# A change to a kernel

A Trainium2 kernel in raw Bass. Each change is traced through the code before it is run; then its result is given, and at the end why.

## The inputs

From the reference program:

~~~python
kernel_name = 'mk_gps_d1_gnn_r32_6f88d7'
~~~

The reference program's inputs, by name, type and shape:

~~~text
x: float32 [625, 256]
src: int32 [20625]
dst: int32 [20625]
edge_attr_64: float32 [20625, 64]
L0_gnn_Wn: float32 [3, 256, 256]
L0_gnn_bn: float32 [3, 256]
L0_gnn_We: float32 [3, 64, 256]
L0_gnn_be: float32 [3, 256]
L0_gnn_Wc: float32 [3, 512, 256]
L0_gnn_bc: float32 [3, 256]
L0_gnn_gamma: float32 [3, 256]
L0_gnn_beta: float32 [3, 256]
L0_mix_t: float32 [4]
L0_mix_w_qkv: float32 [256, 384]
L0_mix_mem_kv: float32 [2, 4, 32, 4]
L0_mix_w_out: float32 [128, 256]
L0_mix_b_out: float32 [256]
L0_mix_g_out: float32 [256]
L0_mix_g_pre: float32 [256]
L0_ffn_w1s: float32 [255, 256]
L0_ffn_b1s: float32 [255]
L0_ffn_w2s: float32 [255, 256, 256]
L0_ffn_b2s: float32 [255, 256]
~~~

## The kernel

This version passes the check below. Parts that the changes do not touch are left out, as marked.

~~~python
import numpy as np
import concourse.bass as bass
from concourse import mybir
from contextlib import ExitStack
F32 = mybir.dt.float32
BF16 = mybir.dt.bfloat16
F16 = mybir.dt.float16
I32 = mybir.dt.int32
ALU = mybir.AluOpType
ACT = mybir.ActivationFunctionType
AX = mybir.AxisListType
N = 625
D = 256
TP = 128
NT = 5
R = NT * TP
LAST = N - 4 * TP
DE = 64
EC = DE + 3
FULL = 2048
SPARE = R - N
EP = 125
EB = 2 * EP
NB = 83
EG = 6
NG = -(-NB // EG)
HR = 6
ED = 3
WX = 22
JX = WX * NT
BD = 512 // NT
E_TAIL = 6 * 512 + (N - 6 * BD) * NT
NL = 3
H, DH, MEM = 4, 32, 4
HID = H * DH
LEVELS = 8
NODES = 2 ** LEVELS - 1
LEAVES = 2 ** (LEVELS - 1)
WIN = 64
NW = 10
RING = 68
PAIRS = RING // 2
EARLY = 25
NS = 16
HEAD = 8
NLHS = 5
SUM_BANKS = (0, 1, 2, 3, 5, 6)
NSEC = 4
RU = 12
EPS_LN = 1e-5
EPS_NORM = 1e-12
SORTED = range(1, LEVELS)
ORDER = (6, 3, 1, 4, 7, 2, 5)
PLACE = {l: t for t, l in enumerate(ORDER)}
FIXED = {l: [n for n in range(2 ** l) if n < HEAD or n % 2] for l in SORTED}
MOVED = {l: 2 ** l - len(FIXED[l]) for l in SORTED}
UNITS = {l: MOVED[l] + NW - 1 for l in SORTED}
BASE = {l: sum(UNITS[m] for m in ORDER[:PLACE[l]]) for l in SORTED}
BASE2 = {l: sum(len(FIXED[m]) for m in ORDER[:PLACE[l]]) for l in SORTED}
PAIR0 = {l: sum(2 ** (m - 1) for m in ORDER[:PLACE[l]]) for l in SORTED}
U = sum(UNITS.values())
U2 = sum(len(f) for f in FIXED.values())
COLS = {l: slice(BASE[l], BASE[l] + UNITS[l]) for l in SORTED}
HALF = ((0, 512), (512, R))
LG_AT = ((5, 0), (5, NODES), (6, 0), (6, NODES), (7, 0))
B2_AT = tuple([(1, k) for k in range(2, 9)] + [(2, k) for k in range(4, 7)])
UPPER = [(l, k) for l in ORDER for k in range(UNITS[l]) if k < len(FIXED[l]) or (l, k) in B2_AT]
UP = {lk: n for n, lk in enumerate(UPPER)}
UP_FIXED = [UP[l, k] for l in ORDER for k in range(len(FIXED[l]))]
Z2_AT = ((4, 0), (7, 0), (5, 0), (4, D), (7, D))
TOP_V = (NW - 1) * WIN * 1025
TOP_PE = (RING - 1) * 4096 + (NW - 1) * D
class Chain:
    def __init__(self, eng, sem):
        self.eng, self.sem, self.n = eng, sem, 0
    def __call__(self, ins):
        ins.then_inc(self.sem, 1)
        self.n += 1
    def wait(self):
        self.eng.wait_ge(self.sem, self.n)
STEP_E = round(EB * N / ((NB - 0.5) * EB) * 2 ** 13)
SHIFT_E = 16
BASE_E = STEP_E // 2 - (WX - 1) * 2 ** 12 + SHIFT_E * 2 ** 13
def first_column(b):
    return max(0, min(N - WX, (b * STEP_E + BASE_E >> 13) - SHIFT_E))
def pieces(c0, c1, step):
    cuts = [c0] + [c for c in range(step, N, step) if c0 < c < c1] + [c1]
    return list(zip(cuts[:-1], cuts[1:]))
def rows(i):
    return TP if i < NT - 1 else LAST
def graph_layer(nc, x, src, dst, edge, Wn, bn, We, be, Wc, bc, gamma, beta, w_qkv, mem_kv, w_out, b_out, g_out,
                g_pre, w1s, b1s, w2s, b2s, out):
    ctx = ExitStack()
    with ctx:
        def sem(name):
            return ctx.enter_context(nc.semaphore(name))
        def sb(name, shape, dt=F32):
            return ctx.enter_context(nc.sbuf_tensor(name, shape, dt))
        def part(region, at, p, *dims):
            n = int(np.prod(dims))
            names = "abcd"[:len(dims)]
            flat = region[0:p, at:at + n]
            if len(dims) == 1:
                return flat
            return flat.rearrange(f"p ({' '.join(names)}) -> p {' '.join(names)}", **dict(zip(names, dims)))
        def part16(region, at, p, dt, *dims):
            n = int(np.prod(dims))
            names = "abcd"[:len(dims)]
            flat = region[0:p, at:at + n // 2].bitcast(dt)
            if len(dims) == 1:
                return flat
            return flat.rearrange(f"p ({' '.join(names)}) -> p {' '.join(names)}", **dict(zip(names, dims)))
        reg = sb("reg", [128, 25768 + 14232])
        xin = part(reg, 25768 + 12824, 128, NT, D)
        acc = sb("acc", [128, NT, D])
        vecT = sb("vecT", [128, 2, 13])
        vec_b = part(reg, 25768 + 11800, 128, 4 * D)
        gamma_b, beta_b, bout_b, gout_b = (vec_b[:, v * D:(v + 1) * D] for v in range(4))
        b1_b = sb("b1_b", [128, NODES])
        w1T = sb("w1T", [128, 2, 256])
        b2t = sb("b2t", [128, 2, D])
        w_root = sb("w_root", [128, 2, D])
        ident = sb("ident", [128, 128])
        ones = sb("ones", [128, 128])
        ones_b = sb("ones_b", [128, 128], BF16)
        zeros_b = sb("zeros_b", [128, 512], BF16)
# ... lines 127 to 134 left out
        w0_i = sb("w0_i", [NB, 2], I32)
        w0 = sb("w0", [NB, 2])
        lim = sb("lim", [NB, 2])
        tw = sb("tw", [NB, 3])
        tab_any = sb("tab_any", [1, 1], I32)
        anyf = sb("anyf", [1, 1])
        idxT = sb("idxT", [EP, 3, NB, 2])
        idxH = sb("idxH", [EP, 3, NB, 2], F16)
        baseT = sb("baseT", [EP, NB])
        stats = sb("stats", [128, NT, 6])
        mv = sb("mv", [128, NT, 2])
        rv = sb("rv", [128, 2, NT])
        rstd = sb("rstd", [128, NT])
        shares = sb("shares", [128, NT])
        epsc = sb("epsc", [128, NT])
# ... lines 150 to 166 left out
        reg_q = reg[:, 25768:]
# ... lines 168 to 196 left out
        z2_0 = part(reg_r, 21648, 128, NT, D)
        rest_0 = part(reg_r, 18576, 128, NT, D)
        parts_0 = [part16(reg_r, 23848 + 640 * q, 128, BF16, NT, D) for q in range(3)]
# ... lines 200 to 213 left out
        AT = part16(reg_q, 7680, 128, F16, NT, R)
# ... lines 215 to 220 left out
        ET = part(reg_q, 10880, 128, R)
# ... lines 222 to 226 left out
        leafb = path[:, :, LEAVES:2 * LEAVES]
        gw = part(reg_q, 2560, 128, NT, 256)
        side = part16(reg_q, 5120, 128, BF16, NT, 256, 2)
        onpath = part(reg_q, 5720, 128, NT, 256)
        xp = part16(reg_q, 7000, 128, BF16, 3, NT, D)
        Pm = part16(reg_q, 8920, 128, BF16, NT, R)
        root = part(reg_q, 10520, 128, NT, D)
        Gw = part(reg_w, 4420, NW - 1, LEAVES)
        cmp = part16(reg_w, 4550, NW - 1, BF16, 2, U)
        pre_i = reg_w[0:1, 4720:4720 + LEAVES].bitcast(I32)
        below_f = part(reg_m, 1024, 128, 128)
        sel = part16(reg_q, 13080, 3 * LEVELS, BF16, LEVELS, 128)
        first = part(reg_q, 13592, 1, U)
# ... lines 240 to 252 left out
        acc2 = part(reg_w, 2880, 128, NW * D // 2)
        second = part(reg_w, 4160, 128, NSEC, D // 2)
        os_ = part(reg_q, 7680, 128, NT, D)
        ps = ctx.enter_context(nc.psum_tensor("ps", [128, 8, 512], F32))
# ... lines 257 to 269 left out
        MADE = {n: i + 1 for i, n in enumerate((
# ... lines 271 to 280 left out
        P_ATT = {n: i + 1 for i, n in enumerate(("mkv", "kT", "kmax", "context", "sums", "qT", "values"))}
# ... lines 282 to 286 left out
        E_main, E_ready, p_c, c_ready, at_ready, at_ready_s, ET_ones, hc_ready = (sem(n) for n in (
            "E_main", "E_ready", "p_c", "c_ready", "at_ready", "at_ready_s", "ET_ones", "hc_ready"))
        AT_V = {b: n + 1 for n, b in enumerate((4, 6))}
        AT_S = {b: n + 1 for n, b in enumerate((0, 1, 2, 3, 5))}
        l_z2, l_z2e, l_y, l_r, l_sq, l_xh, l_t, l_hT = (sem(n) for n in (
            "l_z2", "l_z2e", "l_y", "l_r", "l_sq", "l_xh", "l_t", "l_hT"))
        l_hi, l_mid, l_lo = sem("l_hi"), sem("l_mid"), sem("l_lo")
        def y_of(l, i):
            return l * NT + i + 1 + l
        def hi_of(l, i):
            return 2 + (l - 1) * (NT + 1) + i
        def rest_of(l, i):
            return NT + 2 + (l - 1) * NT + i
        def mid_of(l, i):
            return 2 + (l - 1) * NT + i
        g_y, x1_ready = sem("g_y"), sem("x1_ready")
        x_cut, x_rest = sem("x_cut"), sem("x_rest")
        p_lg, v_side, s_abs, s_gw, path_ready, g_gw, p_root, s_root, g_acc = (sem(n) for n in (
            "p_lg", "v_side", "s_abs", "s_gw", "path_ready", "g_gw", "p_root", "s_root", "g_acc"))
        p_cnt, v_cnt, p_pre, v_pre, p_rk, v_rank, v_Pm, p_gwT, s_gwT = (sem(n) for n in (
            "p_cnt", "v_cnt", "p_pre", "v_pre", "p_rk", "v_rank", "v_Pm", "p_gwT", "s_gwT"))
        colp_ready, tabs_u, pool_tabs, below_ready = (sem(n) for n in ("colp_ready", "tabs_u", "pool_tabs", "below_ready"))
        TABS = {n: i + 1 for i, n in enumerate(("steps", "nodes", "addresses"))}
        p_sort, s_sort, p_rows, s_rows, p_spread, spread_read = (sem(n) for n in (
            "p_sort", "s_sort", "p_rows", "s_rows", "p_spread", "spread_read"))
# ... lines 312 to 314 left out
        def loads_of(p):
            return (in_ring[p % NS], 16 * (p // NS + 1))
        def level_of(p):
            return [l for l in ORDER if PAIR0[l] <= p][-1]
        def last_step(p):
            l = level_of(p)
            if MOVED[l] == 0:
                return BASE[l] + UNITS[l]
            return BASE[l] + max(p - PAIR0[l] + 6, HEAD + 1)
        def blocks(g):
            return range(g * EG, min((g + 1) * EG, NB))
        def registers(ap, engine, top):
            _, values = nc.values_load_multi_w_load_instructions(
                ap, engines=[engine], min_val=0, max_val=top,
                skip_runtime_bounds_check_because="tables of columns that are clamped where they are made")
            return values
        def within(value, top):
            return nc.s_assert_within(value, 0, top,
                                      skip_runtime_bounds_check_because="fields of packed tables, clamped where they are made")
        block = ctx.enter_context(nc.Block())
        def edge_group(e, g):
            to, sem_ = raw[:, g % ED, :].rearrange("p (b c) -> p b c", b=EG), in_ed[g % ED]
            n = len(blocks(g)) - (g == NG - 1)
            frm = edge[g * EG * EB:(g * EG + n) * EB, :].rearrange("(b p c) f -> p b (c f)", p=EP, c=2)
            e.dma_start(to[0:112, 0:n, :], frm[0:112]).then_inc(sem_, 16)
            e.dma_start(to[112:EP, 0:n, :], frm[112:EP]).then_inc(sem_, 16)
            if g == NG - 1:
                last = edge[(NB - 1) * EB:(NB - 1) * EB + EP, :]
                e.dma_start(to[0:63, n, 0:DE], last[0:EP:2]).then_inc(sem_, 16)
                e.dma_start(to[63:EP, n, 0:DE], last[1:EP:2]).then_inc(sem_, 16)
        def groups_to(d):
            return max(b for b in range(NB) if first_column(b) < d) // EG + 1
        def bank_full(e, b):
            if b < 5:
                e.wait_ge(edge_done, groups_to((b + 1) * BD))
            else:
                e.wait_ge(edges_end, 1)
        def raw_loaded(g):
            return (in_ed[g % ED], 32 * (g // ED + 1) + (32 if g == NG - 1 else 0))
        def at_bank(b):
            d0, d1 = b * BD, min((b + 1) * BD, N)
            return (AT[:, :, d0:d1].rearrange("p t d -> p d t"),
                    ps[:, b, 0:(d1 - d0) * NT].rearrange("p (d t) -> p d t", t=NT))
        @block.sync
        def _(e):
            for i in (1, 3):
                e.dma_start(xin[:, i, :], x[i * TP:(i + 1) * TP, :]).then_inc(in_x[i], 16)
            e.dma_start(vrow[12:13, :], g_pre.unsqueeze(0)).then_inc(in_vec, 16)
            for r, v in enumerate((bn, be, gamma, beta)):
                e.dma_start(vrow[3 * r:3 * r + 3, :], v).then_inc(in_vec, 16)
# ... lines 365 to 368 left out
            for j, v in ends:
                e.dma_start(idxi[80:NB - 1, j, :], v[80 * EB:(NB - 1) * EB].rearrange("(g e) -> g e", e=EB)
                            ).then_inc(in_idx, 16)
                for h in range(2):
                    cut = (NB - 1) * EB
                    e.dma_start(idxi[NB - 1:NB, j, h * EP:(h + 1) * EP], v[cut:cut + EP].unsqueeze(0)).then_inc(in_idx, 16)
            for l in range(NL):
                e.dma_start(wn[:, :, l, :], Wn[l].rearrange("(k p) d -> p k d", p=128)).then_inc(in_wn[l], 16)
                e.dma_start(wc[:, :, l, :], Wc[l].rearrange("(k p) d -> p k d", p=128)).then_inc(in_wc[l], 16)
                if l == 0:
                    e.wait_ge(made, MADE["rhs"])
                    e.dma_start(rhs_aug[EC - 1:EC, :, :], bc.unsqueeze(0)).then_inc(in_bc, 16)
                    e.dma_start(mkv[:, :, :], mem_kv.rearrange("s h d m -> (h d) s m")).then_inc(in_mkv, 16)
            for g in range(NL):
# ... lines 383 to 400 left out
            def pair(p):
                l = level_of(p)
                n0 = 2 ** l - 1 + 2 * (p - PAIR0[l])
                e.dma_start(ring[:, p % PAIRS, :].rearrange("p (n c) -> p n c", n=2),
                            w2s[n0:n0 + 2].rearrange("n (p k) d -> p n (k d)", p=128)
                            ).then_inc(in_ring[p % NS], 16)
            e.wait_ge(edges_end, 1)
            e.wait_ge(s_w1T, 1)
            for p in range((NODES - 1) // 2):
                if p == 23:
                    e.wait_ge(l_y, NT)
                if p == EARLY:
                    e.wait_ge(v_rank, 1)
                    e.wait_ge(x_rest, 4)
                    e.wait_ge(g_gw, 1)
                    e.wait_ge(s_root, NT)
                if p == EARLY + 5:
                    e.wait_ge(colp_ready, 1)
# ... lines 419 to 427 left out
            e.wait_ge(added, UP[B2_AT[-1]] + 1)
            e.dma_start(out[0:4 * TP, :].rearrange("(t p) d -> p t d", p=TP), acc[:, 0:NT - 1, :]).then_inc(s_acc, 16)
            e.dma_start(out[4 * TP:4 * TP + 112, :], acc[0:112, NT - 1, :]).then_inc(s_acc, 16)
            e.dma_start(out[4 * TP + 112:N, :], acc[112:LAST, NT - 1, :]).then_inc(s_acc, 16)
            e.wait_ge(s_acc, 48)
            e.wait_ge(s_out, 16 * NT)
        @block.gpsimd
        def _(e):
# ... lines 436 to 440 left out
            e.affine_select(out=ident[:, :], in_=ident[:, :], compare_op=ALU.not_equal, fill=1.0, base=0,
                            pattern=[[-1, 128]], channel_multiplier=1).then_inc(made, 1)
            e.memset(zeros_b[:, :], 0.0).then_inc(made, 1)
            e.memset(ones[:, :], 1.0).then_inc(made, 1)
            c(e.memset(lhs_e, 0.0))
# ... lines 446 to 495 left out
            e.wait_ge(ET_ones, 1)
            e.memset(AT[:, :, N:R], 0.0).then_inc(ET_ones, 1)
            e.wait_ge(acc_ready, 1)
            e.wait_ge(hc_ready, NT)
# ... lines 500 to 531 left out
            for q, parts in enumerate((slice(0, NT - 1), slice(NT - 1, NT))):
                e.wait_ge(x_cut, q + 1)
                e.tensor_tensor(rest[:, parts, :], xf[:, parts, :], xp[:, 0, parts, :], ALU.subtract).then_inc(x_rest, 1)
            e.wait_ge(path_ready, 1)
            for q, parts in enumerate((slice(0, NT - 1), slice(NT - 1, NT))):
                e.wait_ge(x_cut, q + 3)
                e.wait_ge(x_rest, q + 1)
                e.tensor_tensor(xp[:, 2, parts, :], rest[:, parts, :], xp[:, 1, parts, :], ALU.subtract).then_inc(x_rest, 1)
            e.wait_ge(s_gw, 1)
            e.tensor_tensor(onpath[:, :, 0:NODES], gw[:, :, 0:NODES], path[:, :, 1:NODES + 1], ALU.mult).then_inc(g_gw, 1)
            e.wait_ge(v_Pm, NT)
            for i in range(NT):
                e.wait_ge(s_root, i + 1)
                e.tensor_tensor(acc[:, i, :], acc[:, i, :], root[:, i, :], ALU.add).then_inc(g_acc, 1)
            c(e.memset(acc2, 0.0))
            e.wait_ge(tabs_u, TABS["addresses"])
            c.wait()
            for n, (l, k) in enumerate(UPPER):
                u = BASE[l] + k
                if k < len(FIXED[l]) and k % RU == 0:
                    offs = registers(tab_v[0:1, u:u + min(RU, len(FIXED[l]) - k)], mybir.EngineType.Pool, TOP_V)
                e.wait_ge(cleared, n + 1)
                if n >= 1:
                    e.wait_ge(added, n)
                if k < len(FIXED[l]):
                    to = acc2[:, bass.ds(within(offs[k % RU] >> 10, (NW - 1) * WIN) * (D // 2 // WIN), D // 2)]
                    e.tensor_tensor(to, to, second[:, (BASE2[l] + k) % NSEC, :], ALU.add).then_inc(added, 1)
                else:
                    i, half = divmod(B2_AT.index((l, k)), 2)
                    to = acc[half * WIN:(half + 1) * WIN, i, :]
                    e.tensor_tensor(to, to, consts[half * WIN:(half + 1) * WIN, :], ALU.add).then_inc(added, 1)
            e.wait_ge(tokens, 1)
            e.wait_ge(s_acc, 48)
            for j in range(NT):
                e.wait_ge(os_ready, 4 * (j // 2 + 1))
# ... lines 567 to 569 left out
        def _(e):
# ... lines 571 to 576 left out
            def features(g):
                if g == 0:
                    e.wait_ge(made, MADE["er_ones"])
                e.wait_ge(*raw_loaded(g))
                n = 2 * len(blocks(g)) - (g == NG - 1)
                e.copy(er[:, 2 * g * EG:2 * g * EG + n, 0:DE],
                       raw[:, g % ED, 0:n * DE].rearrange("p (n f) -> p n f", f=DE)).then_inc(er_ready, 1)
            def wn_T(l):
                e.wait_ge(p_wnT, l + 1)
                e.copy(WnT[:, l % 2, :, :], ps[:, 5, :].rearrange("p (f k) -> p f k", f=2)).then_inc(s_wnT, 1)
            def raug(l):
                e.wait_ge(p_raug, l + 1)
                e.copy(rhs_aug[0:66, l, :], ps[0:66, 6, 0:D]).then_inc(s_raug, 1)
            def w12(l):
                for k in range(2):
                    e.wait_ge(p_w12, 2 * l + k + 1)
                    e.copy(W12[:, k, l, :], ps[:, 4 + 3 * k, :]).then_inc(s_w12, 1)
            def z2_first(i):
                e.wait_ge(l_z2, i + 1)
                e.copy(z2_0[:, i, :], ps[:, Z2_AT[i][0], Z2_AT[i][1]:Z2_AT[i][1] + D]).then_inc(l_z2e, 1)
            e.wait_ge(made, MADE["ones"])
            c(e.activation(small[:, 0:1], ones[:, 0:1], ACT.Sqrt))
# ... lines 599 to 603 left out
            def token_T(i):
                e.wait_ge(p_xnT, i + 1)
                e.copy(hT[:, :, i * TP:(i + 1) * TP],
                       ps[:, 2 + i % 2, 0:2 * TP].rearrange("p (k t) -> p k t", k=2)).then_inc(s_hT, 1)
            def attend(i):
                e.wait_ge(p_qkv, i + 1)
                e.activation(qkv[:, i, :], ps[:, i % 2, 0:3 * HID], ACT.Copy,
                             scale=small[:, 24 + i:25 + i]).then_inc(s_qkv, 1)
# ... lines 612 to 629 left out
            e.wait_ge(tabs_e, 1)
            e.copy(baseT[:, :], ps[0:EP, 3, 2 * NB:3 * NB]).then_inc(idx_S, 1)
            features(0)
            w12(0)
# ... lines 634 to 648 left out
            e.wait_ge(p_w1T, 1)
            e.copy(w1T[:, :, 0:NODES], ps[:, 5, :].rearrange("p (k n) -> p k n", k=2)[:, :, 0:NODES]).then_inc(s_w1T, 1)
            e.wait_ge(p_att, P_ATT["qT"])
            c(e.copy(qT[:, 0:4 * TP], ps[:, 3, :]))
            e.copy(qT[:, 4 * TP:], ps[:, 6, 0:TP]).then_inc(s_qT, 1)
            for i in range(3):
                z2_first(i)
            features(4)
            for i in range(3, NT):
                z2_first(i)
            for i in range(NT):
                e.wait_ge(v_mo, i + 1)
                e.activation(sq[:, i, :], acc[:, i, :], ACT.Square,
                             accum_out=small[:, 1300 + i:1301 + i]).then_inc(s_sq, 1)
            e.wait_ge(s_sq, NT)
            e.activation(small[:, 1300:1300 + NT], small[:, 1300:1300 + NT], ACT.Sqrt).then_inc(s_sq, 1)
            e.copy(parts_0[0], z2_0).then_inc(l_hi, 1)
            def at_part(b):
                at_to, at_frm = at_bank(b)
                bank_full(e, b)
                e.copy(at_to, at_frm).then_inc(at_ready_s, 1)
            for g in range(5, NG):
                features(g)
                if g == 7:
                    e.wait_ge(l_z2e, NT + 1)
                    e.copy(parts_0[1], rest_0).then_inc(l_mid, 1)
                if g == 10:
                    at_part(0)
                if g == 12:
                    at_part(1)
            at_part(2)
            at_part(3)
# ... lines 681 to 683 left out
            def c_part(n):
                c0, c1 = HALF[n]
                e.wait_ge(p_c, n + 1)
                e.copy(c_row[:, c0:c1], ps[:, 7, 0:c1 - c0]).then_inc(c_ready, 1)
# ... lines 688 to 690 left out
            for l in range(NL):
                if l > 0:
                    def z2_mid(i):
                        e.wait_ge(l_z2e, rest_of(l, i))
                        e.copy(z2[1][:, i, :], z2_rest[:, i % 3, :]).then_inc(l_mid, 1)
                    for i in range(NT):
                        e.wait_ge(l_z2, l * NT + i + 1)
                        e.copy(z2[0][:, i, :], ps[:, i, 0:D]).then_inc(l_hi, 1)
                        if i >= 1:
                            z2_mid(i - 1)
                    z2_mid(NT - 1)
                    e.wait_ge(l_y, y_of(l, -1))
                    e.copy(rhs_aug[96:128, l, :], ps[96:128, NT - 1, 0:D]).then_inc(l_hi, 1)
                def relu(i):
                    e.wait_ge(l_t, l * NT + i + 1)
                    for k in range(2):
                        ins = e.activation(hT[:, k, i * TP:(i + 1) * TP], ps[:, 5 + i % 3, k * TP:(k + 1) * TP], ACT.Relu,
                                           bias=vecT[:, k, 9 + l:10 + l], scale=vecT[:, k, 6 + l:7 + l])
                        if k == 0:
                            c(ins)
                        else:
                            ins.then_inc(l_hT, 1)
# ... lines 713 to 720 left out
            def cut(q, n, frm):
                i0, i1 = (0, NT - 1, NT)[n:n + 2]
                e.copy(xp[:, q, i0:i1, :], frm[:, i0:i1, :]).then_inc(x_cut, 1)
            e.wait_ge(l_r, NL * NT + 1)
            e.activation(rstd[:, 0:NT - 1], rv[:, 1, 0:NT - 1], ACT.Sqrt).then_inc(l_sq, 1)
            def x_T(i):
                e.wait_ge(p_xnT, NT + i + 1)
                e.copy(hT[:, :, i * TP:(i + 1) * TP],
                       ps[:, i, 0:2 * TP].rearrange("p (k t) -> p k t", k=2)).then_inc(s_hT, 1)
# ... lines 730 to 744 left out
            cut(1, 1, rest)
            e.wait_ge(v_side, 2)
            c(e.activation(gw[:, 0:4, 0:NODES].rearrange("p (b t) n -> p b t n", b=2), lg_pairs, ACT.Abs))
            e.activation(gw[:, 4, 0:NODES], ps[:, 7, 0:NODES], ACT.Abs).then_inc(s_abs, 1)
            c.wait()
            e.wait_ge(s_abs, 1)
            e.activation(gw[:, :, 0:NODES], gw[:, :, 0:NODES], ACT.Gelu).then_inc(s_gw, 1)
            e.wait_ge(s_gw, 1)
            e.wait_ge(p_root, 1)
            for i in range(NT):
                e.activation(root[:, i, :], ps[:, i, D:2 * D], ACT.Copy, scale=gw[:, i, 0:1]).then_inc(s_root, 1)
            def sorted_tokens(m):
                k, (c0, c1) = m // 2, HALF[m % 2]
                e.wait_ge(p_sort, m + 1)
                e.copy(xsT[:, k, c0:c1], ps[:, m, 0:c1 - c0]).then_inc(s_sort, 1)
            sorted_tokens(0)
            sorted_tokens(1)
            e.wait_ge(p_rows, 1)
# ... lines 763 to 765 left out
                e.wait_ge(p_spread, n + 1)
                e.copy(nleaf[:, c0:c1], ps[:, (4, 7)[n], 0:c1 - c0]).then_inc(spread_read, 1)
            sorted_tokens(2)
            sorted_tokens(3)
            e.wait_ge(p_tok, 1)
            e.copy(tokp[:, :, :].rearrange("p t q -> p (t q)"), ps[:, 4, 0:2 * NT]).then_inc(s_tok, 1)
            e.wait_ge(g_acc, NT)
            for i in range(NT):
                e.wait_ge(p_gwT, i + 1)
                c(e.copy(gwT[:, 0, i * TP:(i + 1) * TP], ps[:, (7, 2)[i % 2], 0:TP]))
                e.copy(gwT[0:127, 1, i * TP:(i + 1) * TP], ps[0:127, (7, 2)[i % 2], TP:2 * TP]).then_inc(s_gwT, 1)
            for n, (l, k) in enumerate(UPPER):
                e.wait_ge(used2, n + 1)
# ... lines 779 to 791 left out
        def _(e):
# ... lines 793 to 807 left out
            def normal(i):
                e.tensor_scalar(acc[:, i, :], xin[:, i, :], mv[:, i, 0:1], rstd[:, i:i + 1], ALU.subtract,
                                ALU.mult).then_inc(xn_ready, 1)
# ... lines 811 to 854 left out
            e.wait_ge(xn_ready, NT)
            e.tensor_tensor(xin[:, :, :], xin[:, :, :], acc[:, :, :], ALU.add).then_inc(v_xx, 1)
            e.wait_ge(p_idx, 1)
            e.tensor_copy(idxH[:, :, :, :].rearrange("p j b q -> p j q b"),
# ... lines 859 to 861 left out
            e.tensor_copy(tab_any[:, :], anyf[:, :]).then_inc(tabs_e, 1)
            def edge_hots(g):
                if g == 0:
                    e.wait_ge(idx_T, 1)
                    e.wait_ge(made, MADE["iota"])
                if g >= HR:
                    e.wait_ge(edge_done, g - HR + 1)
                b, n = g * EG, len(blocks(g))
                s0 = g % HR * EG
                def pairs(to, w, j):
                    e_keys = idxH[:, j, b:b + n, :].unsqueeze(2).broadcast_to([EP, n, w, 2])
                    return e.tensor_tensor(to, iota2[0:EP, 0:w, :].unsqueeze(1).broadcast_to([EP, n, w, 2]), e_keys,
                                           ALU.is_equal)
                pairs(jhot[:, s0:s0 + n, :, :], JX, 1)
                keys = idxH[:, 2, b:b + n, :].rearrange("p b q -> p (b q)")
                e.tensor_tensor(dhot[:, 2 * s0:2 * (s0 + n), :], iota[0:EP, 0:WX].unsqueeze(1).broadcast_to([EP, 2 * n, WX]),
                                keys.unsqueeze(2).broadcast_to([EP, 2 * n, WX]), ALU.is_equal)
                ins = pairs(bhot[:, s0:s0 + n, :, :], 128, 0)
                ins.then_inc(hots, 1)
# ... lines 881 to 901 left out
            c.wait()
            e.tensor_tensor(qv, qv, qb, ALU.subtract).then_inc(v_sub, 1)
            e.wait_ge(p_att, P_ATT["kmax"])
            e.wait_ge(v_mkv, 1)
            e.tensor_tensor(small[0:MEM, 200:200 + HID], mkvT[:, 0, :], ps[0:MEM, 3, 384:384 + HID],
                            ALU.subtract).then_inc(v_sub, 1)
            Ek = qkv[:, :, HID:2 * HID]
            e.tensor_tensor(Ek, Ek, ps[:, 3, 384:384 + HID].unsqueeze(1).broadcast_to([128, NT, HID]),
                            ALU.subtract).then_inc(v_sub, 1)
            edge_hots(2)
            e.wait_ge(s_exp, 1)
# ... lines 913 to 927 left out
            e.wait_ge(v_xx, 1)
            for i in range(NT):
                e.wait_ge(p_mo, i + 1)
                e.tensor_tensor(acc[:, i, :], ps[:, i % 2, 0:D], bout_b[:, :], ALU.add).then_inc(v_mo, 1)
            for g in range(5, HR):
                edge_hots(g)
            ss2 = small[:, 1300:1300 + NT]
            e.wait_ge(s_sq, NT + 1)
            c(e.tensor_scalar(ss2, ss2, EPS_NORM, float(1.0 / np.sqrt(D)), ALU.max, ALU.mult))
            c.wait()
            c(e.reciprocal(ss2, ss2))
            c.wait()
            for i in range(NT):
                c(e.scalar_tensor_tensor(out=acc[:, i, :], in0=acc[:, i, :], scalar=ss2[:, i:i + 1], in1=gout_b[:, :],
                                         op0=ALU.mult, op1=ALU.mult))
            c.wait()
            e.tensor_tensor(acc[:, :, :], acc[:, :, :], xin[:, :, :], ALU.add).then_inc(acc_ready, 1)
            for g in range(HR, NG):
                edge_hots(g)
                if g == HR:
                    e.wait_ge(l_hi, 1)
                    e.tensor_tensor(rest_0, z2_0, parts_0[0], ALU.subtract).then_inc(l_z2e, 1)
                if g == HR + 2:
                    e.wait_ge(l_mid, 1)
                    e.tensor_tensor(parts_0[2], rest_0, parts_0[1], ALU.subtract).then_inc(l_lo, 1)
            def at_part(b):
                at_to, at_frm = at_bank(b)
                bank_full(e, b)
                e.tensor_copy(at_to, at_frm).then_inc(at_ready, 1)
            e.wait_ge(s_sq, NT)
            at_part(4)
            (again,) = registers(tab_any[0:1, 0:1], mybir.EngineType.DVE, 1)
            with e.If(again > 0):
                e.wait_ge(edge_done, NG)
                w = Chain(e, w_keys)
                e.wait_ge(idx_S, 1)
# ... lines 964 to 1024 left out
                w.wait()
                e.tensor_copy(AT[:, :, N:R], picks[:, :, 128 - SPARE:128]).then_inc(w_hot, 1)
                e.wait_ge(edges_end, 1)
                w(e.tensor_copy(ET[96:128, 0:512], ps[96:128, 0, :]))
# ... lines 1029 to 1040 left out
            def times_share(i):
                tile = slice(i * TP, (i + 1) * TP)
                e.tensor_tensor(hTc[:, :, tile], hT[:, :, tile], c_row[:, tile].unsqueeze(1).broadcast_to([128, 2, TP]),
                                ALU.mult).then_inc(hc_ready, 1)
# ... lines 1045 to 1069 left out
            def tile_end(i):
                e.wait_ge(g_y, i + 1)
                e.scalar_tensor_tensor(out=acc[:, i, :], in0=y[:, i, :], scalar=0.0, in1=acc[:, i, :], op0=ALU.max,
                                       op1=ALU.add).then_inc(x1_ready, 1)
                e.wait_ge(x1_ready, i + 1)
                c(e.bn_stats(stats[:, i, :], acc[:, i, :]))
            def z2_less(l, i):
                if i >= 3:
                    e.wait_ge(l_lo, mid_of(l, i - 3))
                e.wait_ge(l_hi, hi_of(l, i))
                e.tensor_tensor(z2_rest[:, i % 3, :], ps[:, i, 0:D], z2[0][:, i, :], ALU.subtract).then_inc(l_z2e, 1)
            def z2_low(l, i):
                e.wait_ge(l_mid, mid_of(l, i))
                e.tensor_tensor(z2[2][:, i, :], z2_rest[:, i % 3, :], z2[1][:, i, :], ALU.subtract).then_inc(l_lo, 1)
            for l in range(NL - 1):
# ... lines 1085 to 1091 left out
            def norm_end(i0, i1):
                c.wait()
                for i in range(i0, i1):
                    c(e.bn_aggr(mv[:, i, :], stats[:, i, :]))
                c.wait()
                c(e.tensor_scalar(rv[:, 0, i0:i1], mv[:, i0:i1, 1], EPS_LN, None, ALU.add))
                c.wait()
                e.reciprocal(rv[:, 1, i0:i1], rv[:, 0, i0:i1]).then_inc(l_r, 1)
                e.wait_ge(l_sq, NL * NT + (1 if i0 == 0 else 2))
                for i in range(i0, i1):
                    e.tensor_scalar(xf[:, i, :], acc[:, i, :], mv[:, i, 0:1], rstd[:, i:i + 1], ALU.subtract,
                                    ALU.mult).then_inc(xn_ready, 1)
# ... lines 1104 to 1207 left out
            def level_rows(t, n):
                c0, c1 = HALF[n]
                if n == 0:
                    if t > 1:
                        e.wait_ge(lhs_full, BASE[ORDER[t - 1]])
                        e.wait_ge(lhs2_full, BASE2[ORDER[t - 1]])
                    c(e.tensor_scalar(nrow[:, t % 2 * R:(t % 2 + 1) * R], nleaf, LEVELS - 1 - ORDER[t], None,
                                      ALU.logical_shift_right))
                e.wait_ge(p_spread, 2 * t + n + 3)
                e.tensor_tensor(xs[t % 2][:, :, c0:c1], xsT[:, :, c0:c1],
                                ps[:, 5 + n if t == 0 else 7, 0:c1 - c0].unsqueeze(1).broadcast_to([128, 2, c1 - c0]),
                                ALU.mult).then_inc(spread_read, 1)
            def masked(to, t, off, node):
                nodes = nrow[:, t % 2 * R:(t % 2 + 1) * R]
                return e.scalar_tensor_tensor(out=to, in0=nodes[:, bass.ds(off, WIN)].unsqueeze(1).broadcast_to([128, 2, WIN]),
                                              scalar=node, in1=xs[t % 2][:, :, bass.ds(off, WIN)], op0=ALU.is_equal,
                                              op1=ALU.mult)
# ... lines 1225 to 1264 left out
        def _(e):
            def mm(to, lhsT, rhs, start, stop):
                return e.matmul(to, lhsT, rhs, start=start, stop=stop, skip_group_check=True)
            def tr(to, frm, k):
                return e.transpose(to, frm, ident[0:k, 0:k])
            def keep_busy(bank, n):
                for _ in range(n):
                    mm(ps[:, bank, :], zeros_b[:, 0:128], zeros_b[:, :], False, False)
# ... lines 1273 to 1275 left out
            def wn_T(l):
                e.wait_ge(in_wn[l], 16)
                if l > 0:
                    e.wait_ge(s_wnT, l)
                for f in range(2):
                    for k in range(2):
                        ins = tr(ps[:, 5, f * 256 + k * 128:f * 256 + (k + 1) * 128], wn[:, k, l, f * 128:(f + 1) * 128], 128)
                ins.then_inc(p_wnT, 1)
# ... lines 1284 to 1296 left out
            def w12(l):
                e.wait_ge(s_wnT, l + 1)
                for k in range(2):
                    if l == 0:
                        e.wait_ge(s_we, 1)
                    else:
                        e.wait_ge(s_w12, 2 * l + k - 1)
                    for half in range(2):
                        for f in range(2):
                            ins = mm(ps[:, 4 + 3 * k, half * D:(half + 1) * D], WnT[:, l % 2, f, k * 128:(k + 1) * 128],
                                     wc[:, 2 * half + f, l, :], f == 0, f == 1)
                    ins.then_inc(p_w12, 1)
            def token_T(i):
                e.wait_ge(xn_ready, i + 1)
                if i >= 2:
                    e.wait_ge(s_hT, i - 1)
                for k in range(2):
                    ins = tr(ps[:, 2 + i % 2, k * TP:(k + 1) * TP], acc[:, i, k * 128:(k + 1) * 128], 128)
                ins.then_inc(p_xnT, 1)
            def attend(i):
                e.wait_ge(s_hT, i + 1)
                if i >= 2:
                    e.wait_ge(s_qkv, i - 1)
                for k in range(2):
                    ins = mm(ps[:, i % 2, 0:3 * HID], hT[:, k, i * TP:(i + 1) * TP], wq[:, k, :], k == 0, k == 1)
                ins.then_inc(p_qkv, 1)
# ... lines 1323 to 1391 left out
            def z2_first(i):
                b, o = Z2_AT[i]
                if i >= 3:
                    e.wait_ge(l_z2e, i - 2)
                for k in range(2):
                    ins = mm(ps[:, b, o:o + D], hT[:, k, i * TP:(i + 1) * TP], W12[:, k, 0, D:2 * D], k == 0, k == 1)
                ins.then_inc(l_z2, 1)
# ... lines 1399 to 1408 left out
            for i in range(3, NT):
                z2_first(i)
            e.wait_ge(made, MADE["zeros_b"])
            for b in (2, 3, 6, 5, 4, 7, 1, 0):
                if b in (5, 4, 7):
                    e.wait_ge(l_z2e, {5: 3, 4: 4, 7: 5}[b])
                if b < 2:
                    e.wait_ge(v_mo, NT - b)
# ... lines 1417 to 1433 left out
            with e.If(again > 0):
# ... lines 1435 to 1452 left out
                for t in range(NT):
                    mm(ps[:, 0, :], picks[:, t, :], over[:, t, 0:512], t == 0, t == NT - 1)
                    mm(ps[:, 1, 0:N - 512], picks[:, t, :], over[:, t, 512:N], t == 0, t == NT - 1)
                    mm(ps[:, 2, 0:D], picks[:, t, :], z2_0[:, t, :], t == 0, t == NT - 1)
            mm(ps_flat[:, 511:512], zeros_b[:, 0:128], zeros_b[:, 0:1], False, False).then_inc(edges_end, 1)
            def h_w2(l, tiles):
                for i in tiles:
                    e.wait_ge(l_hT, (l - 1) * NT + i + 1)
                    for k in range(2):
                        ins = mm(ps[:, i, 0:D], hT[:, k, i * TP:(i + 1) * TP], W12[:, k, l, D:2 * D], k == 0, k == 1)
                    ins.then_inc(l_z2, 1)
            def own(l, i):
                e.wait_ge(hc_ready, l * NT + i + 1)
                for k in range(2):
                    mm(ps[:, i, 0:D], hTc[:, k, i * TP:(i + 1) * TP], W12[:, k, l, 0:D], l > 0 and i < NT - 1 and k == 0,
                       False)
            def sums(l, i):
                return mm(ps[:, i, 0:D], ET[:, i * TP:(i + 1) * TP], rhs_aug[:, l, :], False, True)
            def around(l, i):
                for j in range(NT):
                    for q in range(3):
                        ins = mm(ps[:, i, 0:D], AT[:, j, i * TP:(i + 1) * TP], (z2 if l else parts_0)[q][:, j, :],
                                 (l == 0 or i == NT - 1) and j == q == 0, False)
                return ins
            def back(l, i):
                e.wait_ge(l_xh, l * NT + i + 1)
                if i >= 3:
                    e.wait_ge(l_hT, l * NT + i - 2)
                for k in range(2):
                    ins = tr(ps[:, 5 + i % 3, k * TP:(k + 1) * TP], xhat[:, i, k * 128:(k + 1) * 128], 128)
                ins.then_inc(l_t, 1)
            def share_row(n):
                c0, c1 = HALF[n]
                return mm(ps[:, 7, 0:c1 - c0], row65[DE:DE + 2, 0:1].broadcast_to([2, 128]), ET[DE:DE + 2, c0:c1], True, True)
# ... lines 1487 to 1489 left out
            e.wait_ge(at_ready_s, AT_S[1])
            e.wait_ge(l_lo, 1)
            around(0, 0)
            e.wait_ge(c_ready, 1)
# ... lines 1494 to 1498 left out
            for i in range(1, NT + 1):
                if i < NT:
                    e.wait_ge(at_ready_s, AT_S[(2, 3, 5, 5)[i - 1]])
                    if i >= 3:
                        e.wait_ge(at_ready, AT_V[(4, 6)[i - 3]])
                    around(0, i)
                own(0, i - 1)
                sums(0, i - 1).then_inc(l_y, 1)
                if i >= 2:
                    back(0, i - 2)
            h_w2(1, range(3))
            back(0, NT - 1)
            for l in range(1, NL):
                h_w2(l, range(3, NT))
                for i in range(NT - 1):
                    e.wait_ge(l_z2e, rest_of(l, i))
                    own(l, i)
                e.wait_ge(l_lo, mid_of(l, NT - 1))
                around(l, NT - 1).then_inc(l_y, 1)
                for i in range(NT):
                    if i < NT - 1:
                        around(l, i)
                    if i in (0, NT - 1):
                        e.wait_ge(l_hi, hi_of(l, NT))
                    if i == NT - 1:
                        own(l, i)
                    sums(l, i).then_inc(l_y, 1)
                    if i >= 2 and l < NL - 1:
                        back(l, i - 2)
                if l < NL - 1:
                    back(l, NT - 2)
                    h_w2(l + 1, range(3))
                    back(l, NT - 1)
            e.wait_ge(in_late, 112)
            for b, n in ((5, 2), (6, 2), (7, 1)):
                mm(ps[:, b, 0:n * NODES].rearrange("p (t n) -> p t n", t=n), ones[0:1, :],
                   b1_b[0:1, :].unsqueeze(1).broadcast_to([1, n, NODES]), True, False)
            keep_busy(7, 12)
            def x_T(i):
                e.wait_ge(xn_ready, NT + i + 1)
                for k in range(2):
                    ins = tr(ps[:, i, k * TP:(k + 1) * TP], xf[:, i, k * 128:(k + 1) * 128], 128)
                ins.then_inc(p_xnT, 1)
            def logits(i):
                b, o = LG_AT[i]
                e.wait_ge(s_hT, NT + i + 1)
                for k in range(2):
                    ins = mm(ps[:, b, o:o + NODES], hT[:, k, i * TP:(i + 1) * TP], w1T[:, k, 0:NODES], False, k == 1)
                ins.then_inc(p_lg, 1)
            x_T(0)
            x_T(1)
# ... lines 1550 to 1560 left out
            keep_busy(4, 8)
            mm(ps[:, 4, 0:D], zeros_b[:, 0:128], zeros_b[:, 0:D], False, False).then_inc(p_root, 1)
            e.wait_ge(made, MADE["zeros_b"])
            e.wait_ge(s_abs, 1)
            keep_busy(7, 2)
            e.wait_ge(path_ready, 1)
            for i in range(NT):
                ins = mm(ps[:, 7, 0:1], leafb[:, i, :], ones_b[:, 0:1], i == 0, i == NT - 1)
# ... lines 1569 to 1584 left out
            def sort_tokens(k, i):
                e.wait_ge(v_Pm, i + 1)
                for q in range(3):
                    for n, (c0, c1) in enumerate(HALF):
                        ins = mm(ps[:, 2 * k + n, 0:c1 - c0], xp[:, q, i, k::2], Pm[:, i, c0:c1],
                                 q == 0 and i == 0, q == 2 and i == NT - 1)
                if i == NT - 1:
                    ins.then_inc(p_sort, 2)
            e.wait_ge(s_root, NT)
            keep_busy(3, 8)
            e.wait_ge(x_rest, 4)
# ... lines 1596 to 1604 left out
            def spread(t, n):
                c0, c1 = HALF[n]
                if t > 0:
                    e.wait_ge(spread_read, 2 * t + n + 2)
                if t == 1:
                    e.wait_ge(s_gwT, NT)
                mm(ps[:, (4, 7)[n] if t < 0 else 5 + n if t == 0 else 7, 0:c1 - c0], sel[:, ORDER[t] if t >= 0 else 0, :],
                   leaf_rows[:, c0:c1], True, True).then_inc(p_spread, 1)
# ... lines 1613 to 1630 left out
            ins.then_inc(p_tok, 1)
            e.wait_ge(g_gw, 1)
            e.wait_ge(s_sort, 3)
            for i in range(NT):
# ... lines 1635 to 1689 left out
_INS = ["x", "src", "dst", "edge_attr_64", "L0_gnn_Wn", "L0_gnn_bn", "L0_gnn_We", "L0_gnn_be", "L0_gnn_Wc", "L0_gnn_bc",
        "L0_gnn_gamma", "L0_gnn_beta", "L0_mix_w_qkv", "L0_mix_mem_kv", "L0_mix_w_out", "L0_mix_b_out",
        "L0_mix_g_out", "L0_mix_g_pre", "L0_ffn_w1s", "L0_ffn_b1s", "L0_ffn_w2s", "L0_ffn_b2s"]
def kernel(**inputs):
# ... lines 1694 to 1699 left out
    for name in _INS:
        a = _np.ascontiguousarray(inputs[name])
        arrays[f"in_{name}_dram"] = a
        args.append(nc.dram_tensor(f"in_{name}_dram", a.shape, _mybir.dt.from_np(a.dtype), kind="ExternalInput").ap())
    out = nc.dram_tensor("out_0_dram", (N, D), F32, kind="ExternalOutput").ap()
# ... lines 1705 to 1708 left out
~~~

## The check

Each version is built for the chip and then run in the instruction-level simulator with its race detector on. The run must end, and the outputs must be finite and agree with the reference within bounds. A version can fail by a data race, a semaphore race, a deadlock, NaN or inf, wrong values, a read of memory that it has not written, or a refusal by the build. The simulator fills memory that was never written with NaN and refuses most reads of bytes that still belong to an earlier tile. The race detector takes semaphore waits and drains, with what follows from them, as order. Queue order serves between TensorE's matmuls and transposes, except in the row-tile case below; on another engine it does not order a compute instruction's write after an earlier compute instruction's read, whatever the distance. It also counts as data races, when nothing orders them, two engines on one PSUM bank and 32-partition quadrant, reads included; two matmuls from different row tiles of one tiling mode into one bank and quadrant; and two Pool instructions in which different Q7 cores both read or both write the same 16 partitions, the cores being counted from each operand's start partition. A wait on an engine's compute instruction covers its earlier compute instructions. Most reads of SBUF or PSUM bytes last written under another tensor's name are refused, padding included.

## Change 1, to the kernel above

~~~diff
--- before.py
+++ after.py
@@ -294,9 +294,9 @@
         def y_of(l, i):
             return l * NT + i + 1 + l
         def hi_of(l, i):
-            return 2 + (l - 1) * (NT + 1) + i
+            return 3 + (l - 1) * (NT + 1) + i
         def rest_of(l, i):
-            return NT + 2 + (l - 1) * NT + i
+            return NT + 3 + (l - 1) * NT + i
         def mid_of(l, i):
             return 2 + (l - 1) * NT + i
         g_y, x1_ready = sem("g_y"), sem("x1_ready")
@@ -353,8 +353,8 @@
             return (in_ed[g % ED], 32 * (g // ED + 1) + (32 if g == NG - 1 else 0))
         def at_bank(b):
             d0, d1 = b * BD, min((b + 1) * BD, N)
-            return (AT[:, :, d0:d1].rearrange("p t d -> p d t"),
-                    ps[:, b, 0:(d1 - d0) * NT].rearrange("p (d t) -> p d t", t=NT))
+            return (AT[:, :, d0:d1],
+                    ps[:, b, 0:(d1 - d0) * NT].rearrange("p (d t) -> p t d", t=NT))
         @block.sync
         def _(e):
             for i in (1, 3):
@@ -654,24 +654,26 @@
             for i in range(3):
                 z2_first(i)
             features(4)
+            e.wait_ge(l_z2e, 3)
+            e.copy(parts_0[0][:, 0:3, :], z2_0[:, 0:3, :]).then_inc(l_hi, 1)
             for i in range(3, NT):
                 z2_first(i)
+            e.wait_ge(l_z2e, NT)
+            e.copy(parts_0[0][:, 3:NT, :], z2_0[:, 3:NT, :]).then_inc(l_hi, 1)
             for i in range(NT):
                 e.wait_ge(v_mo, i + 1)
                 e.activation(sq[:, i, :], acc[:, i, :], ACT.Square,
                              accum_out=small[:, 1300 + i:1301 + i]).then_inc(s_sq, 1)
             e.wait_ge(s_sq, NT)
             e.activation(small[:, 1300:1300 + NT], small[:, 1300:1300 + NT], ACT.Sqrt).then_inc(s_sq, 1)
-            e.copy(parts_0[0], z2_0).then_inc(l_hi, 1)
             def at_part(b):
                 at_to, at_frm = at_bank(b)
                 bank_full(e, b)
                 e.copy(at_to, at_frm).then_inc(at_ready_s, 1)
+            e.wait_ge(l_z2e, NT + 2)
+            e.copy(parts_0[1], rest_0).then_inc(l_mid, 1)
             for g in range(5, NG):
                 features(g)
-                if g == 7:
-                    e.wait_ge(l_z2e, NT + 1)
-                    e.copy(parts_0[1], rest_0).then_inc(l_mid, 1)
                 if g == 10:
                     at_part(0)
                 if g == 12:
@@ -931,6 +933,10 @@
                 e.tensor_tensor(acc[:, i, :], ps[:, i % 2, 0:D], bout_b[:, :], ALU.add).then_inc(v_mo, 1)
             for g in range(5, HR):
                 edge_hots(g)
+            for n, tiles in enumerate((slice(0, 3), slice(3, NT))):
+                e.wait_ge(l_hi, n + 1)
+                e.tensor_tensor(rest_0[:, tiles, :], z2_0[:, tiles, :], parts_0[0][:, tiles, :],
+                                ALU.subtract).then_inc(l_z2e, 1)
             ss2 = small[:, 1300:1300 + NT]
             e.wait_ge(s_sq, NT + 1)
             c(e.tensor_scalar(ss2, ss2, EPS_NORM, float(1.0 / np.sqrt(D)), ALU.max, ALU.mult))
@@ -944,10 +950,7 @@
             e.tensor_tensor(acc[:, :, :], acc[:, :, :], xin[:, :, :], ALU.add).then_inc(acc_ready, 1)
             for g in range(HR, NG):
                 edge_hots(g)
-                if g == HR:
-                    e.wait_ge(l_hi, 1)
-                    e.tensor_tensor(rest_0, z2_0, parts_0[0], ALU.subtract).then_inc(l_z2e, 1)
-                if g == HR + 2:
+                if g == HR + 1:
                     e.wait_ge(l_mid, 1)
                     e.tensor_tensor(parts_0[2], rest_0, parts_0[1], ALU.subtract).then_inc(l_lo, 1)
             def at_part(b):
@@ -1504,9 +1507,12 @@
                     around(0, i)
                 own(0, i - 1)
                 sums(0, i - 1).then_inc(l_y, 1)
-                if i >= 2:
+                if 2 <= i < NT:
                     back(0, i - 2)
-            h_w2(1, range(3))
+                if i == NT:
+                    h_w2(1, range(1))
+                    back(0, NT - 2)
+            h_w2(1, range(1, 3))
             back(0, NT - 1)
             for l in range(1, NL):
                 h_w2(l, range(3, NT))
@@ -1526,8 +1532,9 @@
                     if i >= 2 and l < NL - 1:
                         back(l, i - 2)
                 if l < NL - 1:
+                    h_w2(l + 1, range(1))
                     back(l, NT - 2)
-                    h_w2(l + 1, range(3))
+                    h_w2(l + 1, range(1, 3))
                     back(l, NT - 1)
             e.wait_ge(in_late, 112)
             for b, n in ((5, 2), (6, 2), (7, 1)):
~~~

### Trace

1. The hunks in order.
   - (a) `hi_of` and `rest_of` rise by one: thresholds on `l_hi` and `l_z2e`.
   - (b) `at_bank` iterates (t, d) instead of (d, t) over AT and PSUM banks 0-6.
   - (c) ScalarE: the `parts_0[0]` copy splits into tiles 0-2 and 3-4, each adding 1 to `l_hi`, with new waits `l_z2e` 3 and `NT`. The `parts_0[1]` copy moves ahead of `features(5)` and waits for `NT + 2`.
   - (d) VectorE: the `rest_0` subtraction splits in two, moves ahead of the `ss2` work, and adds 2 to `l_z2e`.
   - (e) VectorE: the `parts_0[2]` subtraction moves from group 8 to group 7.
   - (f) TensorE: `h_w2` for tile 0 of the next layer moves ahead of `back(l, NT - 2)`, in layer 0 and in the loop.

2. Hunk (a), totals. `l_hi` before layer 1 now gets 2. The first `z2[0]` copy of layer 1 brings it to 3, and `hi_of(1, 0)` = 3. The `rhs_aug` copy is the sixth of that layer, giving 8 = `hi_of(1, 5)`. For layer 2, `hi_of(2, 0)` = 9, which is 8 + 1. `l_z2e` before layer 1 gets 5 + 2 = 7, and `rest_of(1, 0)` = 8; `rest_of(2, 4)` = 17, against 7 + 10 = 17. The totals agree. Totals say nothing yet about which increment comes when.

3. Hunk (b). For bank 0, d1 - d0 = BD = 102, so 510 columns are read as (102, 5) and viewed as p t d with a step of 5 over d. AT is viewed directly as [128, 5, 102]. Element (t, d) still takes PSUM column 5d + t, and the shapes match. For bank 6, d runs from 612 to 625: 13 columns, 65 words. The values are unchanged. The output is fp16 in SBUF and the fp32 source is in PSUM, so the narrow-write rule for PSUM does not apply. This hunk alters only the walking order.

4. Hunk (c), the first copy. ScalarE runs `z2_first(0..2)`, each with `.then_inc(l_z2e, 1)`, then `features(4)`, then `e.wait_ge(l_z2e, 3)`. Can anything else raise `l_z2e` by then? VectorE's first increment waits for `l_hi` 1, which this very copy posts. So at this point only ScalarE has counted: value 3 means tiles 0, 1 and 2 are in `z2_0`. That wait is sound.

5. Hunk (c), the second copy. After the first `l_hi` increment, ScalarE issues `z2_first(3)` and `z2_first(4)`, bringing its own share to 4 and 5. Then it runs `e.wait_ge(l_z2e, NT)`, with `NT` = 5. VectorE, meanwhile, has `e.wait_ge(l_hi, n + 1)`; for n = 0 that is `l_hi` 1, already posted. It then subtracts tiles 0-2 and does `.then_inc(l_z2e, 1)` on the same semaphore. Question: does something hold this VectorE increment until ScalarE's fourth and fifth have landed?

6. Candidates for that order. Before the new block VectorE waits for `p_mo` up to 5, writes `v_mo`, and runs `edge_hots(5)`. With g = 5 < HR = 6 there is no `edge_done` wait there. `e.wait_ge(s_sq, NT + 1)` would cover ScalarE's copies, since the Square and Sqrt follow them, but it stands after the new block. `l_hi` 1 covers ScalarE only up to the first copy. `p_mo` comes from TensorE. Its matmuls are in left-out lines, but the `v_mo` waits for banks 1 and 0 need those results first, and the `l_z2e` waits of 4 and 5 stand in the printed bank loop after `for i in range(3, NT): z2_first(i)`. No printed line makes `p_mo` depend on ScalarE having evacuated tiles 3 and 4. In the old code the subtraction waited for the one `l_hi` increment, posted after all five copies, so the order was closed; the split removed that.

7. The values by hand. One schedule: ScalarE posts 1, 2, 3 and `l_hi` 1; VectorE posts the fourth; `z2_first(3)` posts the fifth. ScalarE's wait for 5 is then met while `z2_first(4)` may still be in flight, and the copy of `z2_0[:, 3:NT, :]` can read tile 4 early. Being on the same engine does not help, since the check accepts waits and drains as order there. In another schedule ScalarE's two land first and the same wait is met by them. Different increments can meet one wait.

8. Other readers of the same count. TensorE's loop `for b in (2, 3, 6, 5, 4, 7, 1, 0)` waits `{5: 3, 4: 4, 7: 5}[b]`. For b = 5 the count of 3 is ScalarE's alone. For b = 4 the value 4 was meant as the copy of tile 3 at (4, D), and it can now be VectorE's increment. For b = 7 the value 5 was meant as tile 4 at (7, D), and it can be four ScalarE increments plus one of VectorE's. TensorE could then start on bank 4 or 7 while ScalarE still reads it, a bank collision by the Trainium skill's PSUM page. The waits in `z2_first` itself, `i - 2` = 1 and 2, stay safe.

9. Later waits in the group. VectorE's second subtraction waits for `l_hi` 2, after ScalarE's wait for 5. `e.wait_ge(l_z2e, NT + 2)` needs all seven increments, so it is exact. The cycle check: ScalarE posts both `l_hi` increments before its `v_mo` and `NT + 2` waits, and VectorE needs nothing later from ScalarE before its two subtractions. No deadlock follows.

10. Hunk (e). `parts_0[2]` waits for `l_mid` 1, posted by ScalarE after the complete `rest_0`. The move by one group needs only `edge_done` 2, and ScalarE's post comes before `features(5)`. What occupied `rest_0`'s bytes before its earlier first write is in left-out lines, so that is not judged.

11. Hunk (f). `h_w2(1, range(1))` waits for `l_hT` 1, which needs `back(0, 0)`, issued at i = 2, long before. It writes bank 0, whose layer-0 result led through `l_xh` to that same transpose. `l_z2` still gets its increments in tile order. `h_w2(2, range(1))` waits for `l_hT` 6, which comes from `back(1, 0)`, already issued. The order closes here.

12. Weighing. The threshold sums, the AT view and the TensorE reordering hold. The deciding place is `l_z2e`: VectorE's first increment is unordered with ScalarE's fourth and fifth, while waits for 4 and 5 exist on TensorE and ScalarE. The ambiguity follows from the program order itself; the early read of `z2_0` and the bank conflict are its possible consequences on some schedules. The forecast is a semaphore race on `l_z2e`, with a data race as the second possibility.

Verdict before the run: it fails with a semaphore race (chance of passing: 5 in 100).

### Result

The version failed with a semaphore race.

~~~text
SemaphoreRace: PE (I-9792) waits for semaphore $203 l_z2e >= 4, which can be met by DVE (I-4029) (incremented it to 4) and also by Activation (I-3040) (incremented it to 5): on hardware the wait may pass after either.
~~~

## Trying a fix

Step 7's unordered increments, read as step 8 reads TensorE's bank-4 wait: PE I-9792 waits for l_z2e 4; DVE I-4029 is the first rest_0 subtraction, Activation I-3040 a late `z2_first` copy. VectorE must post only behind l_hi 2; one post keeps the early subtraction and exact counts.

~~~diff
--- before.py
+++ after.py
@@ -297,5 +297,5 @@
             return 3 + (l - 1) * (NT + 1) + i
         def rest_of(l, i):
-            return NT + 3 + (l - 1) * NT + i
+            return NT + 2 + (l - 1) * NT + i
         def mid_of(l, i):
             return 2 + (l - 1) * NT + i
@@ -671,5 +671,5 @@
                 bank_full(e, b)
                 e.copy(at_to, at_frm).then_inc(at_ready_s, 1)
-            e.wait_ge(l_z2e, NT + 2)
+            e.wait_ge(l_z2e, NT + 1)
             e.copy(parts_0[1], rest_0).then_inc(l_mid, 1)
             for g in range(5, NG):
@@ -936,6 +936,7 @@
             for n, tiles in enumerate((slice(0, 3), slice(3, NT))):
                 e.wait_ge(l_hi, n + 1)
-                e.tensor_tensor(rest_0[:, tiles, :], z2_0[:, tiles, :], parts_0[0][:, tiles, :],
-                                ALU.subtract).then_inc(l_z2e, 1)
+                ins = e.tensor_tensor(rest_0[:, tiles, :], z2_0[:, tiles, :], parts_0[0][:, tiles, :],
+                                      ALU.subtract)
+            ins.then_inc(l_z2e, 1)
             ss2 = small[:, 1300:1300 + NT]
             e.wait_ge(s_sq, NT + 1)
~~~

The single VectorE increment now follows l_hi 2, which ScalarE posts after its wait for l_z2e 5, so values 1 to 5 are ScalarE's alone. The sixth covers both subtractions, since a wait on an engine's compute instruction covers its earlier compute instructions. `rest_of(1, 0)` = 7 is again the next count. The remaining risk is a race the first fault hid: rest_0 and parts_0 are written earlier, over bytes whose former use is likely in left-out lines. Chance of passing: 77 in 100.

The patched version passed the check.

The run confirms that the patch cures the race: VectorE's one post on `l_z2e` follows ScalarE's five. The patched version was not run on a chip. The first subtraction keeps its early start and gives up only a post of its own, for which no printed line waits separately. "VectorE must post only behind l_hi 2" is too strong: a post on `l_z2e` need only be ordered after ScalarE's five, for which a VectorE wait for `l_z2e` 5 would do too, and a separate semaphore would also serve. No run tested the other hunks alone.

## Why change 1 failed

Different increments must not be able to meet one wait unless the one that it did not count is ordered after the wait or after those that it counted. Before the change, the single `l_hi` post followed all five copies; the split posts it first after three, so VectorE's increment can come before ScalarE's fourth. On a chip TensorE may write bank 4 while ScalarE reads it, which the Trainium skill's PSUM page calls a collision with error 1004 and wrong reads. That schedule was not run on a chip.

The trace in hindsight. The forecast of a semaphore race was right. Steps 5 and 6 decided it, and step 8 named the very wait reported. Step 6 rested partly on left-out lines for `p_mo`; the message settles that they supply no order. Step 10 left open the earlier owner of `rest_0`'s bytes; the patched version keeps the early write, so the check finds no fault there. The early read of tile 4 in step 7 and the bank conflict in step 8 were not reported; the patched version has neither, since only ScalarE raises `l_z2e` to 5.

To carry over. When a copy that gates another engine is split so that the engine starts earlier, and both engines increment one semaphore, list every wait on that semaphore and the increments that it counts, and check that every other increment is ordered after the wait or after the counted ones.
